# A change to a kernel

A Trainium2 kernel in Tile. Each change is traced through the code before it is run; then its result is given, and at the end why.

## The inputs

From the reference program:

~~~python
kernel_name = 'mk_macaron_d1_jaxref_r8_043eac'
_drawn_inputs = setup_inputs
def setup_inputs(seed: int=0):
    np.random.seed(seed)
    _w = jnp.asarray
    def _L0_attn_setup():
        import jax, jax.numpy as jnp
        import numpy as np
        from jax import lax
        N_EMBD = 128
        N_HEAD = 16
        HEAD_DIM = N_EMBD // N_HEAD
        EPS = 1e-06
        B, T = (4, 256)
        def _feature_map(x):
            return jax.nn.elu(x) + 1.0
        key = jax.random.key(seed)
        ks = jax.random.split(key, 5)
        scale = 1.0 / np.sqrt(N_EMBD)
        return {'x': jax.random.normal(ks[0], (B, T, N_EMBD), jnp.float32), 'W_attn': jax.random.normal(ks[1], (N_EMBD, 3 * N_EMBD), jnp.float32) * scale, 'b_attn': jax.random.normal(ks[2], (3 * N_EMBD,), jnp.float32) * 0.01, 'W_proj': jax.random.normal(ks[3], (N_EMBD, N_EMBD), jnp.float32) * scale, 'b_proj': jax.random.normal(ks[4], (N_EMBD,), jnp.float32) * 0.01}
    _L0_attn_in = _L0_attn_setup()
    def _L0_ffn_setup():
        import jax, jax.numpy as jnp
        import numpy as np
        B, S = (4, 64)
        H = 128
        I = 352
        E = 8
        K = 2
        IS = 176
        key = jax.random.key(seed)
        ks = jax.random.split(key, 8)
        def init(k, shape, fan_in):
            return (jax.random.normal(k, shape, jnp.float32) / np.sqrt(fan_in)).astype(jnp.float32)
        return {'hidden_states': jax.random.normal(ks[0], (B, S, H), jnp.float32), 'gate_w': init(ks[1], (H, E), H), 'Wg': init(ks[2], (E, H, I), H), 'Wu': init(ks[3], (E, H, I), H), 'Wd': init(ks[4], (E, I, H), I), 'Sg': init(ks[5], (H, IS), H), 'Su': init(ks[6], (H, IS), H), 'Sd': init(ks[7], (IS, H), IS)}
    _L0_ffn_in = _L0_ffn_setup()
    _d = {'L0_attn_x': _L0_attn_in['x'], 'L0_attn_W_attn': _L0_attn_in['W_attn'], 'L0_attn_b_attn': _L0_attn_in['b_attn'], 'L0_attn_W_proj': _L0_attn_in['W_proj'], 'L0_attn_b_proj': _L0_attn_in['b_proj'], 'L0_ffn_gate_w': _L0_ffn_in['gate_w'], 'L0_ffn_Wg': _L0_ffn_in['Wg'], 'L0_ffn_Wu': _L0_ffn_in['Wu'], 'L0_ffn_Wd': _L0_ffn_in['Wd'], 'L0_ffn_Sg': _L0_ffn_in['Sg'], 'L0_ffn_Su': _L0_ffn_in['Su'], 'L0_ffn_Sd': _L0_ffn_in['Sd']}
    _x0 = _d['L0_attn_x']
    _d['L0_attn_x'] = jax.random.normal(jax.random.fold_in(jax.random.key(seed), 1), (32, 256, 128), dtype=_x0.dtype)
    del _x0
    return _d
def setup_inputs(seed=0):
    import zlib
    import numpy as np
    out = dict(_drawn_inputs(seed))
    spreads = {}
    factors = {'L0_attn_b_attn': 3.526, 'L0_attn_b_proj': 3.795}
    for name, (base, spread) in spreads.items():
        noise = np.random.default_rng([zlib.crc32(name.encode()), seed]).standard_normal(out[name].shape)
        drawn = base * np.exp(spread * noise) if base else spread * noise
        out[name] = jnp.asarray(drawn.astype(out[name].dtype))
    for name, factor in factors.items():
        out[name] = (out[name] * factor).astype(out[name].dtype)
    return out
~~~

## The kernel

This version passes the check below. Parts that the changes do not touch are left out, as marked.

~~~python
import math
from contextlib import ExitStack
import concourse.bass as bass
import concourse.tile as tile
from concourse import mybir
from concourse._compat import with_exitstack
from concourse.ap import dram_disjoint_views
from concourse.bass import ds
from concourse.masks import make_identity, make_upper_triangular
FP = mybir.dt.float32
FR = mybir.dt.float32r
BF = mybir.dt.bfloat16
I32 = mybir.dt.int32
U32 = mybir.dt.uint32
AF = mybir.ActivationFunctionType
ALU = mybir.AluOpType
AX = mybir.AxisListType
P = 128
LN_EPS = 1e-5
DEN_EPS = 1e-6
N_HEAD = 16
HD = 8
E = 8
NT = 4
GROUPS = ((2, 0), (3, 0), (3, 0), (4, 2), (2, 3), (2, 3), (0, 4), (0, 2), (0, 2))
TAIL = True
XQ = 2
START = 3
WAFTER = 2
WPOOL = 3
PREP = 0
TAGS = {"gu": "gu", "e": "e", "o": "o"}
BANKS = {"gu": 2, "e": 2, "o": 4}
NEWTON = True
CAPS = {"ffn": 2, "attn": 2, "hi": 2, "ex": 1, "sh": 1, "y": 1, "pk": 2}
BUFS = {"x0": 3, "x1": 4, "x2": 3, "xn": 1, "xr": 3, "pk": 2, "kv": 2, "hT": 3, "hi": 2, "hTe": 3}
WIDTH = {"W": 1, "M": 4, "A": 2, "F": 2, "E": 1}
RATE = (1.1, 1.0, 0.9)
XR_ACT = False
@with_exitstack
def kernel_body(
    ctx: ExitStack,
    tc: tile.TileContext,
    x: bass.AP,
    w_attn: bass.AP,
    b_attn: bass.AP,
    w_proj: bass.AP,
    b_proj: bass.AP,
    gate_w: bass.AP,
# ... lines 50 to 56 left out
    groups=GROUPS,
):
    nc = tc.nc
    B, T, C = x.shape
    I = wg.shape[2]
    IS = sg.shape[1]
    NB = B // 2
    assert C == P and T == 2 * P and N_HEAD * HD == C and wg.shape[0] == E
    sizes = [sum(g) for g in groups]
    group_of = {}
    for f in range(2):
        order = [i for i, g in enumerate(groups) for _ in range(g[f])]
        assert len(order) == NB
        group_of.update({(f, n): i for n, i in enumerate(order)})
    assert max(sizes) <= 8
    K3 = 118
    CH = (0, 117, 234)
    KS = (117, 117, 118)
    ISH = IS // 2
    NW = 2 * IS + E
    CR = C + 1
    xv = x.rearrange("b (p s) d -> p b s d", s=2)
    ov = out.rearrange("b (p s) d -> p b s d", s=2)
    const = ctx.enter_context(tc.tile_pool(name="const", bufs=1))
    work = ctx.enter_context(tc.tile_pool(name="work", bufs=2))
    small = ctx.enter_context(tc.tile_pool(name="small", bufs=3))
    ps = ctx.enter_context(tc.tile_pool(name="ps", bufs=8, space=bass.MemoryType.PSUM))
    marks = {"pe": [], "sp": [], "fill": [], "act": []}
    def load_register(engine, key, back, ap, max_val, min_val=0):
        with ExitStack() as s:
            if len(marks[key]) >= back:
                s.enter_context(tc.issue_after(marks[key][-back]))
            return engine.value_load(ap, min_val=min_val, max_val=max_val)
    def psum(name, tag="o"):
        return ps.tile([P, 512], FP, tag=TAGS[tag], name=name, bufs=BANKS[TAGS[tag]])
    xd = [nc.dram_tensor(f"xd{f}", (NB, P, NT, C), FP, kind="Internal").ap() for f in range(2)]
    X = {}
    def load_x(n, stage):
        X[n] = work.tile([P, NT, C], FP, tag=f"x{stage}", name=f"x{stage}_{n}", bufs=BUFS[f"x{stage}"])
        if stage == 0:
            nc.sync.dma_start(
                X[n].rearrange("p (b s) d -> p b s d", s=2), xv[:, 2 * n : 2 * n + 2]
            )
        else:
            nc.sync.dma_start(X[n], xd[stage - 1][n])
    for n in range(BUFS["x0"]):
        load_x(n, 0)
    sh0 = work.tile([P, NW], FP, tag="qkv", name="sh0")
    nc.scalar.dma_start(sh0[:, 0:IS], sg)
    nc.scalar.dma_start(sh0[:, IS : 2 * IS], su)
    nc.scalar.dma_start(sh0[:, 2 * IS : NW], gate_w)
    sd_sb = const.tile([ISH, 2, C], FP, tag="sd", name="sd_sb")
    nc.scalar.dma_start(sd_sb, sd.rearrange("(c p) h -> p c h", c=2))
    ident = const.tile([P, P], FP, tag="ident", name="ident")
    make_identity(nc, ident)
    striu = const.tile([P, P], FP, tag="striu", name="striu")
    make_upper_triangular(nc, striu, val=1.0, diag=False)
    striu_b = const.tile([P, P], BF, tag="striu_b", name="striu_b")
    nc.vector.tensor_copy(striu_b, striu)
    ones_b = const.tile([P, P], BF, tag="ones_b", name="ones_b")
    nc.vector.memset(ones_b, 1.0)
    neg_half = const.tile([P, NT], FP, tag="nhalf", name="neg_half")
    nc.gpsimd.memset(neg_half, -0.5)
    NJX = 2 * NT * max(sizes) + E - 1
    iota_i = const.tile([P, NJX], I32, tag="iota_i", name="iota_i")
    nc.gpsimd.iota(iota_i, pattern=[[1, NJX]], base=0, channel_multiplier=0)
    iota = const.tile([P, NJX], FP, tag="iota", name="iota")
    nc.vector.tensor_copy(iota, iota_i)
    iota128 = const.tile([P, NJX], FP, tag="iota128", name="iota128")
    nc.vector.tensor_scalar_mul(iota128, iota, float(P))
    part_i = const.tile([P, 1], I32, tag="part_i", name="part_i")
    nc.gpsimd.iota(part_i, pattern=[[0, 1]], base=0, channel_multiplier=1)
    part_iota = const.tile([P, 1], FP, tag="part_iota", name="part_iota")
    nc.vector.tensor_copy(part_iota, part_i)
    part_iota128 = const.tile([P, 1], FP, tag="part_iota128", name="part_iota128")
    nc.vector.tensor_scalar_mul(part_iota128, part_iota, float(P))
    tri8 = const.tile([P, E, E], FP, tag="tri8", name="tri8")
    nc.vector.tensor_tensor(
        tri8,
        iota[:, 0:E].unsqueeze(2).to_broadcast([P, E, E]),
        iota[:, 0:E].unsqueeze(1).to_broadcast([P, E, E]),
        ALU.is_ge,
    )
    zero = const.tile([P, CR], FP, tag="zero", name="zero")
    nc.gpsimd.memset(zero, 0.0)
    one_row_f = work.tile([33, P], FP, tag="sv", name="one_row_f", bufs=1)
    nc.vector.memset(one_row_f, 1.0)
    one_row = const.tile([33, P], FR, tag="one_row", name="one_row")
    nc.vector.tensor_copy(one_row, one_row_f)
    capoff = {}
    for g in sorted(set(sizes)):
        caps = (NT * g + 1) * P
        t = const.tile([P, E], BF, tag=f"capoff{g}", name=f"capoff{g}")
        nc.vector.tensor_scalar_mul(t, iota[:, 0:E], float(caps // P))
        capoff[g] = t
    def split(hi, lo, src, engine=None):
        (engine.tensor_copy if engine else nc.scalar.copy)(hi, src)
        (engine or nc.vector).tensor_tensor(lo, src, hi, ALU.subtract)
    sh_hi = const.tile([P, NW], FR, tag="sh_hi", name="sh_hi")
    sh_lo = const.tile([P, NW], FR, tag="sh_lo", name="sh_lo")
    split(sh_hi, sh_lo, sh0)
    W_hi = const.tile([P, E, 2 * I], FR, tag="W_hi", name="W_hi")
    W_lo = const.tile([P, E, 2 * I], FR, tag="W_lo", name="W_lo")
    wd_sb = const.tile([K3, E, 3, C], FP, tag="wd", name="wd_sb")
    wa_hi = const.tile([P, 3 * C], FR, tag="wa_hi", name="wa_hi")
    wa_lo = const.tile([P, 3 * C], FR, tag="wa_lo", name="wa_lo")
    ba = const.tile([33, 3 * C], FR, tag="ba", name="ba")
    bp = const.tile([33, C], FR, tag="bp", name="bp")
    wp_sb = const.tile([P, C], FP, tag="wp", name="wp_sb")
    w0 = []
    for tag, bufs, n in (
        ("prod", 1, 1), ("kv", 2, 1), ("kv", 2, 1), ("pk", 2, 1), ("pk", 2, 1), ("ex", 1, 1), ("qkv", 2, 2)
    ):
        t = work.tile([P, n, 2 * I], FP, tag=tag, name=f"w0_{len(w0)}", bufs=bufs)
        w0 += [t[:, i, :] for i in range(n)]
    def load_weights():
        for e in range(E):
            nc.sync.dma_start(w0[e][:, 0:I], wg[e])
            nc.sync.dma_start(w0[e][:, I : 2 * I], wu[e])
        for c in range(3):
            nc.sync.dma_start(
                wd_sb[0 : KS[c], :, c, :],
                wd[:, CH[c] : CH[c] + KS[c], :].rearrange("e p h -> p e h"),
            )
        nc.sync.dma_start(wp_sb, w_proj)
    def prep_weights():
        load_weights()
        wa = work.tile([P, 3 * C], FP, tag="hi_e", name="w0_attn")
        nc.sync.dma_start(wa, w_attn)
        b0 = work.tile([33, 3 * C], FP, tag="lo_e", name="b0")
        p0 = work.tile([33, C], FP, tag="y_b", name="p0", bufs=1)
        for r in (0, 32):
            nc.sync.dma_start(b0[r : r + 1, :], b_attn.unsqueeze(0))
            nc.sync.dma_start(p0[r : r + 1, :], b_proj.unsqueeze(0))
        for e in range(E):
            if e < WPOOL:
                split(W_hi[:, e, :], W_lo[:, e, :], w0[e], nc.gpsimd)
                continue
            while len(marks["act"]) < WAFTER + e - WPOOL:
                yield 0, 0, 0.5
            with tc.issue_after(marks["act"][-1]):
                split(W_hi[:, e, :], W_lo[:, e, :], w0[e])
            yield 0, 1.0, 0.5
        split(wa_hi, wa_lo, wa)
        yield 0, 1.0, 4.0
        bz = work.tile([33, 3 * C], FP, tag="hi_e", name="bz")
        nc.vector.memset(bz, 0.0)
        nc.vector.tensor_copy(ba, bz)
        nc.vector.tensor_copy(ba[0:1, :], b0[0:1, :])
        bh = work.tile([33, 3 * C], FR, tag="lo_e", name="bh")
        nc.vector.tensor_copy(bh[32:33, :], b0[32:33, :])
        nc.vector.tensor_tensor(ba[32:33, :], b0[32:33, :], bh[32:33, :], ALU.subtract)
        nc.vector.tensor_copy(bp, bz[:, 0:C])
        nc.vector.tensor_copy(bp[0:1, :], p0[0:1, :])
        nc.vector.tensor_copy(bh[32:33, 0:C], p0[32:33, :])
        nc.vector.tensor_tensor(bp[32:33, :], p0[32:33, :], bh[32:33, 0:C], ALU.subtract)
        yield 0, 1.0, 4.0
# ... lines 214 to 216 left out
    def acquire(*keys):
        while any(live[k] >= (CAPS[k] if done or k != "ffn" else BUFS["xr"]) for k in keys):
            yield 0, 0, 0.25
        for k in keys:
            live[k] += 1
    def release(*keys):
        for k in keys:
            live[k] -= 1
    def layernorm(xt, name, xn):
        st = small.tile([P, NT, 6], FP, tag="st", name=f"st_{name}")
        mv = small.tile([P, NT, 2], FP, tag="mv", name=f"mv_{name}")
# ... lines 228 to 230 left out
        ve = small.tile([P, NT], FP, tag="ve", name=f"ve_{name}")
        nc.vector.tensor_scalar_add(ve, mv[:, :, 1], LN_EPS)
        rstd = small.tile([P, NT], FP, tag="rstd", name=f"rstd_{name}")
        if NEWTON:
# ... lines 235 to 237 left out
            t = small.tile([P, NT], FP, tag="nt", name=f"nt_{name}")
# ... lines 239 to 245 left out
        shift = small.tile([P, NT], FP, tag="shift", name=f"shift_{name}")
# ... lines 247 to 256 left out
    def transposed_split(src, name, tag):
        pt = psum(f"pt_{name}")
        for j in range(NT):
            nc.tensor.transpose(pt[:, j * P : (j + 1) * P], src[:, j, :], ident)
        hi = work.tile([P, NT, P], FR, tag=f"hi_{tag}", name=f"hi_{name}", bufs=BUFS["hi"])
        lo = work.tile([P, NT, P], FR, tag=f"lo_{tag}", name=f"lo_{name}", bufs=BUFS["hi"])
        split(hi.rearrange("p j d -> p (j d)"), lo.rearrange("p j d -> p (j d)"), pt)
        return hi, lo
    def matmul3(dst, hi, lo, w_hi, w_lo, start=True):
        nc.tensor.matmul(dst, hi, w_hi, start=start, stop=False)
        nc.tensor.matmul(dst, hi, w_lo, start=False, stop=False)
        nc.tensor.matmul(dst, lo, w_hi, start=False, stop=True)
    class Group:
        def __init__(self, number, n):
            self.n = self.left = n
            self.slot = {}
            self.name = f"{number}"
            nt = NT * self.n
            self.caps = (nt + 1) * P
            self.nj = 2 * nt + E - 1
            rows = E * self.caps + E * P
            self.xs = nc.dram_tensor(f"xs{self.name}", (rows, CR), FP, kind="Internal").ap()
            self.views = dram_disjoint_views(self.xs, 2 * nt + E + 1)
            self.ys = nc.dram_tensor(
                f"ys{self.name}", (self.nj, P, C), FP, kind="Internal"
            ).ap()
            def own(shape, dt, tag):
                return const.tile(shape, dt, tag=tag + self.name, name=tag + self.name)
            self.oh = own([P, nt, 2, E], BF, "oh")
            self.pos = own([P, nt, 2], I32, "pos")
            self.cpos = own([P, nt, 2], I32, "cpos")
            self.eri = own([P, 2], I32, "eri")
            self.runs = own([P, self.n, E], BF, "run")
            nc.sync.dma_start(self.views[2 * nt + E][E * self.caps : rows].rearrange(
                "(k p) d -> p k d", p=P), zero.unsqueeze(1).to_broadcast([P, E, CR]))
    def ffn_head(G, f, n):
        name = f"a{f}_{n}"
        xt = X[n]
        yield from acquire("ffn")
        xr = work.tile([P, 2, NT, CR], FP, tag="xr", name=f"xr_{name}", bufs=BUFS["xr"])
        xn = xr[:, 0, :, 0:C]
        yield from layernorm(xt, name, xn)
        yield from acquire("hi")
        hi, lo = transposed_split(xn, name, "a")
        xr_copy = nc.scalar.copy if XR_ACT else nc.vector.tensor_copy
        xr_copy(xr[:, 1, :, 0:C], xn)
        yield 0.43, 1.0, 1.8
        v8 = small.tile([P, NT, 8], FP, tag="v8", name=f"v8_{name}")
        i8 = small.tile([P, NT, 8], U32, tag="i8", name=f"i8_{name}")
        hT, hh = [], []
        yield from acquire("sh")
        for j in range(NT):
            ph = psum(f"ph_{name}_{j}")
            matmul3(ph[:, 0:NW], hi[:, j, :], lo[:, j, :], sh_hi, sh_lo)
            s = work.tile([P, IS], FP, tag="s_sh", name=f"s_{name}_{j}")
# ... lines 312 to 314 left out
            h = work.tile([P, IS], FP, tag="h_sh", name=f"h_{name}_{j}", bufs=4)
# ... lines 316 to 319 left out
        for i in range(0, NT, 2):
# ... lines 321 to 327 left out
            t = work.tile([ISH, 2, 2, P], FP, tag="hT_sh", name=f"hT_{name}_{i}", bufs=BUFS["hT"])
# ... lines 329 to 333 left out
        idx = small.tile([P, NT, 2], FP, tag="idx", name=f"idx_{name}")
        nc.vector.tensor_copy(idx, i8[:, :, 0:2])
        gap = small.tile([P, NT], FP, tag="gap", name=f"gap_{name}")
        nc.vector.tensor_tensor(gap, v8[:, :, 1], v8[:, :, 0], ALU.subtract)
        th = small.tile([P, NT], FP, tag="th", name=f"th_{name}")
# ... lines 339 to 348 left out
        m = small.tile([P, NT, E], BF, tag="m", name=f"m_{name}")
# ... lines 350 to 358 left out
        before = G.runs[:, slot - 1, :] if not first else None
# ... lines 360 to 374 left out
        with nc.allow_low_precision("counts up to the tiles of a group"):
            if first:
                nc.vector.tensor_reduce(run, m.rearrange("p j e -> p e j"), AX.X, ALU.add)
            else:
                rs = small.tile([P, E], BF, tag="rs", name=f"rs_{name}")
                nc.vector.tensor_reduce(rs, m.rearrange("p j e -> p e j"), AX.X, ALU.add)
                nc.vector.tensor_tensor(run, rs, before, ALU.add)
        rk = small.tile([P, NT, 2, E], FP, tag="rk", name=f"rk_{name}")
        nc.vector.tensor_tensor(rk, prv.unsqueeze(2).to_broadcast([P, NT, 2, E]), oh, ALU.mult)
        rf = small.tile([P, NT, 2], FP, tag="rf", name=f"rf_{name}")
        nc.vector.tensor_reduce(rf, rk, AX.X, ALU.add)
        nc.vector.tensor_copy(G.pos[:, t0 : t0 + NT, :], rf)
        for k, a in enumerate((-0.25, 0.25)):
            nc.vector.tensor_scalar(xr[:, k, :, C], th, a, 0.25, ALU.mult, ALU.add)
        yield 0.1, 0.9, 1.5
        for j in range(NT):
            for k in range(2):
                nc.gpsimd.indirect_dma_start(
                    out=G.views[2 * (t0 + j) + k],
                    out_offset=bass.IndirectOffsetOnAxis(
                        ap=G.pos[:, t0 + j, k : k + 1], axis=0
                    ),
                    in_=xr[:, k, j, :],
                    in_offset=None,
                )
        py = psum(f"py_{name}")
        for j in range(NT):
            for c in range(2):
                nc.tensor.matmul(
                    py[:, j * C : (j + 1) * C],
                    hT[j // 2][:, j % 2, c, :],
                    sd_sb[:, c, :],
                    start=c == 0,
                    stop=c == 1,
                )
        xf = xt.rearrange("p j d -> p (j d)")
        nc.vector.scalar_tensor_tensor(xf, py, 0.5, xf, ALU.mult, ALU.add)
        nc.sync.dma_start(xd[f][n], X.pop(n))
        release("ffn")
        yield 1.7, 0.6, 10.0
        G.left -= 1
        if not G.left:
            yield from group_end(G)
    def group_end(G):
        name = G.name
        nt = NT * G.n
        pc = psum(f"pc_{name}")
        nc.tensor.matmul(pc[:, 0:E], ones_b, G.runs[:, G.n - 1, :], start=True, stop=True)
        cnt = small.tile([P, E], FP, tag="cnt", name=f"cnt_{name}")
        nc.vector.tensor_copy(cnt, pc[:, 0:E])
        zp_f = small.tile([P, E], FP, tag="zp_f", name=f"zp_f{name}")
        nc.vector.scalar_tensor_tensor(
            zp_f, iota[:, 0:E], float(G.caps), cnt, ALU.mult, ALU.add
        )
        zp = small.tile([P, E], I32, tag="zp", name=f"zp_{name}")
        nc.vector.tensor_copy(zp, zp_f)
        for e in range(E):
            r = load_register(
                nc.sync, "fill", 8, zp[0:1, e : e + 1], e * G.caps + nt * P, e * G.caps
            )
            d = nc.sync.dma_start(G.views[2 * nt + e][ds(r, P), :], zero)
            marks["fill"].append(d.ins)
        big = work.tile([P, E, nt], FP, tag="ex", name=f"big1_{name}", bufs=1)
        nc.vector.tensor_tensor(
            big,
            cnt.unsqueeze(2).to_broadcast([P, E, nt]),
            iota128[:, 0:nt].unsqueeze(1).to_broadcast([P, E, nt]),
            ALU.is_gt,
        )
        ne = small.tile([P, E], FP, tag="ne", name=f"ne_{name}")
        nc.vector.tensor_reduce(ne, big, AX.X, ALU.add)
        cm = small.tile([P, E, E], FP, tag="cm", name=f"cm_{name}")
        nc.vector.tensor_tensor(cm, tri8, ne.unsqueeze(1).to_broadcast([P, E, E]), ALU.mult)
        cum = small.tile([P, E], FP, tag="cum", name=f"cum_{name}")
        nc.vector.tensor_reduce(cum, cm, AX.X, ALU.add)
        past = small.tile([P, E], FP, tag="past", name=f"past_{name}")
        nc.vector.tensor_scalar(past, cum, part_iota, None, ALU.is_le)
        er = small.tile([P, 2], FP, tag="er", name=f"er_{name}")
        nc.vector.tensor_reduce(er[:, 0:1], past, AX.X, ALU.add)
        step = small.tile([P, E], FP, tag="step", name=f"step_{name}")
# ... lines 455 to 457 left out
        nc.vector.tensor_tensor(er[:, 1:2], er[:, 1:2], part_iota128, ALU.add)
        nc.vector.tensor_scalar_min(er[:, 0:1], er[:, 0:1], float(E - 1))
        nc.vector.tensor_copy(G.eri, er)
        yield 0.1, 2.0, 2.0
        dl = small.tile([P, E], FP, tag="dl", name=f"dl_{name}")
        nc.vector.tensor_tensor(dl, cum, ne, ALU.subtract)
        nc.vector.tensor_scalar_mul(dl, dl, float(P))
        dl2 = small.tile([P, E], FP, tag="dl2", name=f"dl2_{name}")
        nc.vector.scalar_tensor_tensor(
            dl2, iota[:, 0:E], -float(G.caps), dl, ALU.mult, ALU.add
        )
        q = work.tile([P, nt, 2, E], FP, tag="ex", name=f"q_{name}", bufs=1)
        nc.vector.tensor_tensor(
            q,
            G.oh,
            dl2.unsqueeze(1).unsqueeze(1).to_broadcast([P, nt, 2, E]),
            ALU.mult,
        )
        qr = small.tile([P, nt, 2], FP, tag="qr", name=f"qr_{name}", bufs=1)
        nc.vector.tensor_reduce(qr, q, AX.X, ALU.add)
        pf = small.tile([P, nt, 2], FP, tag="pf", name=f"pf_{name}", bufs=1)
        nc.vector.tensor_copy(pf, G.pos)
# ... lines 480 to 482 left out
    def experts(G):
        name = G.name
        nj = G.nj
        quads = [list(range(q, min(q + 4, nj))) for q in range(0, nj, 4)]
        loaded, prepped = {}, {}
        def load(q):
            xq = work.tile([P, 4, CR], FP, tag="xq", name=f"xq_{name}_{q}", bufs=2)
            for i, j in enumerate(quads[q]):
                r = load_register(
                    nc.sync, "sp", 8, G.eri[j : j + 1, 1:2], E * G.caps + (E - 1) * P
                )
                d = nc.sync.dma_start(xq[:, i, :], G.xs[ds(r, P), :])
                marks["sp"].append(d.ins)
            loaded[q] = xq
        def prep(q):
            js = quads[q]
            xq = loaded.pop(q)
            w = len(js) * P
            pt = psum(f"ptq_{name}_{q}", "o" if TAIL and alone else "e")
            for i in range(len(js)):
                nc.tensor.transpose(pt[:, i * P : (i + 1) * P], xq[:, i, 0:C], ident)
            hi = work.tile([P, 4, P], FR, tag="hi_e", name=f"hiq_{name}_{q}")
            lo = work.tile([P, 4, P], FR, tag="lo_e", name=f"loq_{name}_{q}")
            split(
                hi.rearrange("p j d -> p (j d)")[:, 0:w],
                lo.rearrange("p j d -> p (j d)")[:, 0:w],
                pt[:, 0:w],
            )
            p = small.tile([P, 4], FP, tag="pq", name=f"pq_{name}_{q}")
            nc.vector.tensor_copy(p[:, 0 : len(js)], xq[:, 0 : len(js), C])
            prepped[q] = (hi, lo, p)
        hs, hTs, regs, yqs = {}, {}, {}, {}
        def gate_up(j):
            q, i = divmod(j, 4)
            hi, lo, _ = prepped[q]
            ev = load_register(nc.tensor, "pe", 3, G.eri[j : j + 1, 0:1], E - 1)
            regs[j] = ev
            tag = "o" if TAIL and alone and j % 2 else "gu"
            pg = psum(f"pg_{name}_{j}", tag)
            pu = psum(f"pu_{name}_{j}", tag)
            matmul3(
                pg[:, 0:I], hi[:, i, :], lo[:, i, :],
                W_hi[:, ds(ev, 1), 0:I], W_lo[:, ds(ev, 1), 0:I],
            )
            matmul3(
                pu[:, 0:I], hi[:, i, :], lo[:, i, :],
                W_hi[:, ds(ev, 1), I : 2 * I], W_lo[:, ds(ev, 1), I : 2 * I],
            )
            s = work.tile([P, I], FP, tag="s_e", name=f"s_{name}_{j}")
            nc.scalar.activation(s, pg[:, 0:I], AF.Silu)
            h = work.tile([P, I], FP, tag="h_e", name=f"h_{name}_{j}")
            nc.vector.tensor_tensor(h, s, pu[:, 0:I], ALU.mult)
            hs[j] = h
        def turn(j):
            h = hs.pop(j)
            pth = psum(f"pth_{name}_{j}", "e")
            for c in range(3):
                nc.tensor.transpose(
                    pth[0:K3, c * P : (c + 1) * P], h[:, CH[c] : CH[c] + K3], ident
                )
            hT = work.tile([K3, 3, P], FP, tag="hT_e", name=f"hT_{name}_{j}", bufs=BUFS["hTe"])
            nc.scalar.copy(hT.rearrange("p c d -> p (c d)"), pth[0:K3, 0 : 3 * P])
            hTs[j] = hT, pth
        def down(j):
            q, i = divmod(j, 4)
            js = quads[q]
            if i == 0:
                yqs[q] = work.tile([P, 4, C], FP, tag="yq", name=f"yq_{name}_{q}")
            p = prepped[q][2]
            hT, pth = hTs.pop(j)
            py = pth[:, 3 * P : 4 * P]
            ev = regs.pop(j)
            for c in range(3):
                mm = nc.tensor.matmul(
                    py,
                    hT[0 : KS[c], c, :],
                    wd_sb[0 : KS[c], ds(ev, 1), c, :],
                    start=c == 0,
                    stop=c == 2,
                )
            marks["pe"].append(mm.ins)
            yq = yqs[q]
            nc.scalar.activation(
                yq[:, i, :], py, AF.Copy, scale=p[:, i : i + 1]
            )
            if j == js[-1]:
                nc.sync.dma_start(
                    G.ys[js[0] : js[0] + len(js)].rearrange("j p d -> p j d"),
                    yq[:, 0 : len(js), :],
                )
        for q in range(XQ):
# ... lines 574 to 589 left out
    def combine(G, f, n, last):
        t0 = NT * G.slot[f, n]
        ysf = G.ys.rearrange("j p d -> (j p) d")
        xt = X[n]
        for k in range(2):
            for j in range(NT):
                nc.gpsimd.indirect_dma_start(
                    out=xt[:, j, :],
                    out_offset=None,
                    in_=ysf,
                    in_offset=bass.IndirectOffsetOnAxis(
                        ap=G.cpos[:, t0 + j, k : k + 1], axis=0
                    ),
                    compute_op=ALU.add,
                )
        yield 0, 0, 13.0
        if last:
            nc.sync.dma_start(
                ov[:, 2 * n : 2 * n + 2], xt.rearrange("p (b s) d -> p b s d", s=2)
            )
            yield 0, 0, 1.0
    def attention(n):
        name = f"b{n}"
        xt = X[n]
        yield from acquire("attn")
        xn = work.tile([P, NT, C], FP, tag="xn", name=f"xn_{name}", bufs=BUFS["xn"])
        yield from layernorm(xt, name, xn)
        yield from acquire("hi", "ex")
        hi, lo = transposed_split(xn, name, "a")
        yield 0.43, 0.6, 1.8
        qkv = work.tile([P, NT, 3 * C], FP, tag="qkv", name=f"qkv_{name}")
        ex = work.tile([P, NT, 2 * C], FP, tag="ex", name=f"ex_{name}", bufs=1)
        for j in range(NT):
            pq = psum(f"pq_{name}_{j}")
            nc.tensor.matmul(pq[:, 0 : 3 * C], one_row, ba, start=True, stop=False)
            matmul3(pq[:, 0 : 3 * C], hi[:, j, :], lo[:, j, :], wa_hi, wa_lo, start=False)
            nc.scalar.copy(qkv[:, j, :], pq[:, 0 : 3 * C])
            nc.scalar.activation(ex[:, j, :], pq[:, 0 : 2 * C], AF.Relu, scale=-1.0)
            yield 0.65, 0, 0.5 if j < NT - 1 else 1.5
        release("hi")
        nc.scalar.activation(ex, ex, AF.Exp, scale=-1.0)
        qk = qkv[:, :, 0 : 2 * C]
        nc.vector.scalar_tensor_tensor(qk, qk, 0.0, ex, ALU.max, ALU.add)
        release("ex")
        yield 0, 1.2, 4.0
        yield from acquire("y", "pk")
        HH = N_HEAD
        y = work.tile([P, NT, HH, HD], FP, tag="y_b", name=f"y_{name}", bufs=1)
        def heads(t, j, part):
            return t[:, j, part * C : (part + 1) * C].rearrange("p (h i) -> p h i", i=HD)
        def own_scores(b):
            je, jo = 2 * b, 2 * b + 1
            qq = work.tile([P, 3, HH, HD], FP, tag="qq", name=f"qq_{name}_{b}")
            for i, (a, c) in enumerate(((je, je), (jo, je), (jo, jo))):
                nc.gpsimd.tensor_tensor(qq[:, i], heads(qk, a, 0), heads(qk, c, 1), ALU.mult)
            return qq
        def sums(b):
            je, jo = 2 * b, 2 * b + 1
            kv = work.tile([P, 8 * C], FP, tag="kv", name=f"kv_{name}_{b}", bufs=BUFS["kv"])
            pk = work.tile([P, 9 * C], FP, tag="pk", name=f"pk_{name}_{b}", bufs=BUFS["pk"])
# ... lines 650 to 664 left out
        for b in range(2):
            je, jo = 2 * b, 2 * b + 1
            pk = pks[b]
            nd = work.tile([P, 2, HH, HD + 1], FP, tag="nd", name=f"nd_{name}_{b}")
            for part in range(3):
                pS = psum(f"pS_{name}_{b}_{part}")
                w = 512 if part < 2 else C
                nc.tensor.matmul(
                    pS[:, 0:w], striu, pk[:, part * 512 : part * 512 + w], start=True, stop=True
                )
                prod = work.tile([P, 2, w], FP, tag="prod", name=f"prod_{name}_{b}_{part}", bufs=1)
                hs = slice(part * HH // 2, (part + 1) * HH // 2) if part < 2 else slice(0, HH)
                for s, j in enumerate((je, jo)):
                    q = heads(qk, j, 0)
                    if part < 2:
                        nc.vector.tensor_tensor(
                            prod[:, s].rearrange("p (h j i) -> p h j i", j=HD, i=HD),
                            pS.rearrange("p (h j i) -> p h j i", j=HD, i=HD),
                            q[:, hs, :].unsqueeze(2).to_broadcast([P, HH // 2, HD, HD]),
                            ALU.mult,
                        )
# ... lines 686 to 713 left out
            sv = work.tile([P, 3, HH, HD + 1], FP, tag="sv", name=f"sv_{name}_{b}", bufs=1)
# ... lines 715 to 724 left out
            rden = small.tile([P, 2, HH], FP, tag="rden", name=f"rden_{name}_{b}")
            nc.vector.tensor_scalar_add(rden, nd[:, :, :, HD], DEN_EPS)
            nc.vector.reciprocal(rden, rden)
            nc.vector.tensor_tensor(
                y[:, je : jo + 1],
                nd[:, :, :, 0:HD],
                rden.unsqueeze(3).to_broadcast([P, 2, HH, HD]),
                ALU.mult,
            )
            release("pk")
            yield 0, 1.8, 1.0
        pyt = psum(f"pyt_{name}")
        for j in range(NT):
            nc.tensor.transpose(
                pyt[:, j * P : (j + 1) * P], y[:, j].rearrange("p h i -> p (h i)"), ident
            )
        yT = work.tile([P, NT, P], FP, tag="y_b", name=f"yT_{name}", bufs=1)
        nc.scalar.copy(yT.rearrange("p j d -> p (j d)"), pyt)
        yield 0.43, 0, 1.0
        po = psum(f"po_{name}")
        nc.tensor.matmul(
            po.rearrange("p (j d) -> p j d", j=NT),
            one_row,
            bp.unsqueeze(1).to_broadcast([33, NT, C]),
            start=True,
            stop=False,
        )
# ... lines 752 to 759 left out
    Gs = {}
    def group(f, n):
        i = group_of[f, n]
        if i not in Gs:
            Gs[i] = Group(i, sizes[i])
        return Gs[i]
    def head_block(n):
        G = group(0, n)
        if n >= BUFS["x0"]:
            load_x(n, 0)
        yield 0, 0, 3.0
        yield from ffn_head(G, 0, n)
    def middle_block(n):
        G = group(1, n)
        load_x(n, 1)
        yield from combine(group(0, n), 0, n, False)
        yield from attention(n)
        yield from ffn_head(G, 1, n)
    def final_block(n):
        load_x(n, 2)
        yield from combine(group(1, n), 1, n, True)
    lanes = {
        "W": [("W", 0, lambda n: prep_weights())],
        "M": [("M", n, middle_block) for n in range(NB)],
        "A": [("A", n, head_block) for n in range(NB)],
        "F": [("F", n, final_block) for n in range(NB)],
        "E": [("E", i, lambda i: experts(Gs[i])) for i in range(len(groups))],
    }
    active = []
    now = dve = 0.0
    def ready_at(kind, n):
        if kind in "MF":
            return done.get(("E", group_of["MF".index(kind), n]), math.inf)
        if kind == "E":
            return done.get(("route", n), math.inf)
        return 0.0
# ... lines 796 to 831 left out
_INS = [
# ... lines 833 to 845 left out
_OUTS = [((32, 256, 128), "float32")]
def kernel(**inputs):
# ... lines 848 to 854 left out
    for name in _INS:
        a = _np.ascontiguousarray(inputs[name])
        arrays[f"in_{name}_dram"] = a
        args.append(
            nc.dram_tensor(
# ... lines 860 to 862 left out
    for i, (shape, dtype) in enumerate(_OUTS):
        dt = _mybir.dt.from_np(_np.dtype(dtype))
        args.append(nc.dram_tensor(f"out_{i}_dram", shape, dt, kind="ExternalOutput").ap())
# ... lines 866 to 871 left out
~~~

## The check

Each version is built for the chip and then run in the instruction-level simulator with its race detector on. The run must end, and the outputs must be finite and agree with the reference within bounds. A version can fail by a data race, a semaphore race, a deadlock, NaN or inf, wrong values, a read of memory that it has not written, or a refusal by the build. The simulator fills memory that was never written with NaN and refuses most reads of bytes that still belong to an earlier tile. Tile gives a tile its slot at its first write; tiles of one tag take their slots in the order in which the code first writes them, while other ready work may be reordered; a deadlock over slots is found when the kernel is built.

## Change 1, to the kernel above

~~~diff
--- before.py
+++ after.py
@@ -28,12 +28,13 @@
 START = 3
 WAFTER = 2
 WPOOL = 3
+GSTEP = 4
 PREP = 0
 TAGS = {"gu": "gu", "e": "e", "o": "o"}
 BANKS = {"gu": 2, "e": 2, "o": 4}
 NEWTON = True
 CAPS = {"ffn": 2, "attn": 2, "hi": 2, "ex": 1, "sh": 1, "y": 1, "pk": 2}
-BUFS = {"x0": 3, "x1": 4, "x2": 3, "xn": 1, "xr": 3, "pk": 2, "kv": 2, "hT": 3, "hi": 2, "hTe": 3}
+BUFS = {"x0": 3, "x1": 4, "x2": 3, "xn": 1, "xr": 3, "pk": 2, "kv": 2, "hT": 3, "hi": 2, "hTe": 3, "prod": 1, "ex": 1, "qkv": 2, "y": 1}
 WIDTH = {"W": 1, "M": 4, "A": 2, "F": 2, "E": 1}
 RATE = (1.1, 1.0, 0.9)
 XR_ACT = False
@@ -74,7 +75,11 @@
     KS = (117, 117, 118)
     ISH = IS // 2
     NW = 2 * IS + E
-    CR = C + 1
+    CR = C + 2
+    assert groups[-1][0] == 0
+    LAST = len(groups) - 1
+    TAILN = groups[-1][1]
+    TROWS = TAILN * NT * P
     xv = x.rearrange("b (p s) d -> p b s d", s=2)
     ov = out.rearrange("b (p s) d -> p b s d", s=2)
     const = ctx.enter_context(tc.tile_pool(name="const", bufs=1))
@@ -101,7 +106,7 @@
             nc.sync.dma_start(X[n], xd[stage - 1][n])
     for n in range(BUFS["x0"]):
         load_x(n, 0)
-    sh0 = work.tile([P, NW], FP, tag="qkv", name="sh0")
+    sh0 = work.tile([P, NW], FP, tag="qkv", name="sh0", bufs=BUFS["qkv"])
     nc.scalar.dma_start(sh0[:, 0:IS], sg)
     nc.scalar.dma_start(sh0[:, IS : 2 * IS], su)
     nc.scalar.dma_start(sh0[:, 2 * IS : NW], gate_w)
@@ -130,6 +135,8 @@
     nc.vector.tensor_copy(part_iota, part_i)
     part_iota128 = const.tile([P, 1], FP, tag="part_iota128", name="part_iota128")
     nc.vector.tensor_scalar_mul(part_iota128, part_iota, float(P))
+    part_iota4 = const.tile([P, 1], FP, tag="part_iota4", name="part_iota4")
+    nc.vector.tensor_scalar_mul(part_iota4, part_iota, float(NT))
     tri8 = const.tile([P, E, E], FP, tag="tri8", name="tri8")
     nc.vector.tensor_tensor(
         tri8,
@@ -143,6 +150,14 @@
     nc.vector.memset(one_row_f, 1.0)
     one_row = const.tile([33, P], FR, tag="one_row", name="one_row")
     nc.vector.tensor_copy(one_row, one_row_f)
+    nc.vector.tensor_scalar_add(zero[:, C + 1 : CR], part_iota, float(TROWS))
+    place = const.tile([P, NT], FP, tag="place", name="place")
+    nc.vector.tensor_scalar(
+        place, iota[:, 0:NT], part_iota4, None, ALU.add
+    )
+    acc = [
+        nc.dram_tensor(f"acc{i}", (TROWS + P, C), FP, kind="Internal").ap() for i in range(2)
+    ]
     capoff = {}
     for g in sorted(set(sizes)):
         caps = (NT * g + 1) * P
@@ -164,10 +179,10 @@
     bp = const.tile([33, C], FR, tag="bp", name="bp")
     wp_sb = const.tile([P, C], FP, tag="wp", name="wp_sb")
     w0 = []
-    for tag, bufs, n in (
-        ("prod", 1, 1), ("kv", 2, 1), ("kv", 2, 1), ("pk", 2, 1), ("pk", 2, 1), ("ex", 1, 1), ("qkv", 2, 2)
+    for tag, n in (
+        ("prod", 1), ("kv", 1), ("kv", 1), ("pk", 1), ("pk", 1), ("ex", 1), ("qkv", 2)
     ):
-        t = work.tile([P, n, 2 * I], FP, tag=tag, name=f"w0_{len(w0)}", bufs=bufs)
+        t = work.tile([P, n, 2 * I], FP, tag=tag, name=f"w0_{len(w0)}", bufs=BUFS[tag])
         w0 += [t[:, i, :] for i in range(n)]
     def load_weights():
         for e in range(E):
@@ -184,7 +199,7 @@
         wa = work.tile([P, 3 * C], FP, tag="hi_e", name="w0_attn")
         nc.sync.dma_start(wa, w_attn)
         b0 = work.tile([33, 3 * C], FP, tag="lo_e", name="b0")
-        p0 = work.tile([33, C], FP, tag="y_b", name="p0", bufs=1)
+        p0 = work.tile([33, C], FP, tag="y_b", name="p0", bufs=BUFS["y"])
         for r in (0, 32):
             nc.sync.dma_start(b0[r : r + 1, :], b_attn.unsqueeze(0))
             nc.sync.dma_start(p0[r : r + 1, :], b_proj.unsqueeze(0))
@@ -268,6 +283,7 @@
         nc.tensor.matmul(dst, lo, w_hi, start=False, stop=True)
     class Group:
         def __init__(self, number, n):
+            self.number = number
             self.n = self.left = n
             self.slot = {}
             self.name = f"{number}"
@@ -275,7 +291,8 @@
             self.caps = (nt + 1) * P
             self.nj = 2 * nt + E - 1
             rows = E * self.caps + E * P
-            self.xs = nc.dram_tensor(f"xs{self.name}", (rows, CR), FP, kind="Internal").ap()
+            w = self.width = CR if number == LAST else C + 1
+            self.xs = nc.dram_tensor(f"xs{self.name}", (rows, w), FP, kind="Internal").ap()
             self.views = dram_disjoint_views(self.xs, 2 * nt + E + 1)
             self.ys = nc.dram_tensor(
                 f"ys{self.name}", (self.nj, P, C), FP, kind="Internal"
@@ -287,8 +304,18 @@
             self.cpos = own([P, nt, 2], I32, "cpos")
             self.eri = own([P, 2], I32, "eri")
             self.runs = own([P, self.n, E], BF, "run")
+            if number == LAST:
+                nc.sync.dma_start(
+                    acc[1][0:TROWS].rearrange("(k p) d -> p k d", p=P),
+                    zero[:, 0:C].unsqueeze(1).to_broadcast([P, TAILN * NT, C]),
+                )
+                for a in acc:
+                    nc.sync.dma_start(a[TROWS : TROWS + P], zero[:, 0:C])
             nc.sync.dma_start(self.views[2 * nt + E][E * self.caps : rows].rearrange(
-                "(k p) d -> p k d", p=P), zero.unsqueeze(1).to_broadcast([P, E, CR]))
+                "(k p) d -> p k d", p=P), zero[:, 0:w].unsqueeze(1).to_broadcast([P, E, w]))
+    def block_of(a, n):
+        b = n - (NB - TAILN)
+        return a[b * NT * P : (b + 1) * NT * P].rearrange("(p j) d -> p j d", j=NT)
     def ffn_head(G, f, n):
         name = f"a{f}_{n}"
         xt = X[n]
@@ -384,6 +411,13 @@
         rf = small.tile([P, NT, 2], FP, tag="rf", name=f"rf_{name}")
         nc.vector.tensor_reduce(rf, rk, AX.X, ALU.add)
         nc.vector.tensor_copy(G.pos[:, t0 : t0 + NT, :], rf)
+        if G.number == LAST:
+            b = n - (NB - TAILN)
+            nc.vector.tensor_scalar_add(
+                xr[:, :, :, C + 1],
+                place.unsqueeze(1).to_broadcast([P, 2, NT]),
+                float(b * NT * P),
+            )
         for k, a in enumerate((-0.25, 0.25)):
             nc.vector.tensor_scalar(xr[:, k, :, C], th, a, 0.25, ALU.mult, ALU.add)
         yield 0.1, 0.9, 1.5
@@ -394,7 +428,7 @@
                     out_offset=bass.IndirectOffsetOnAxis(
                         ap=G.pos[:, t0 + j, k : k + 1], axis=0
                     ),
-                    in_=xr[:, k, j, :],
+                    in_=xr[:, k, j, 0 : G.width],
                     in_offset=None,
                 )
         py = psum(f"py_{name}")
@@ -409,7 +443,10 @@
                 )
         xf = xt.rearrange("p j d -> p (j d)")
         nc.vector.scalar_tensor_tensor(xf, py, 0.5, xf, ALU.mult, ALU.add)
-        nc.sync.dma_start(xd[f][n], X.pop(n))
+        if G.number < LAST:
+            nc.sync.dma_start(xd[f][n], X.pop(n))
+        else:
+            nc.sync.dma_start(block_of(acc[0], n), X.pop(n))
         release("ffn")
         yield 1.7, 0.6, 10.0
         G.left -= 1
@@ -432,9 +469,9 @@
             r = load_register(
                 nc.sync, "fill", 8, zp[0:1, e : e + 1], e * G.caps + nt * P, e * G.caps
             )
-            d = nc.sync.dma_start(G.views[2 * nt + e][ds(r, P), :], zero)
+            d = nc.sync.dma_start(G.views[2 * nt + e][ds(r, P), :], zero[:, 0 : G.width])
             marks["fill"].append(d.ins)
-        big = work.tile([P, E, nt], FP, tag="ex", name=f"big1_{name}", bufs=1)
+        big = work.tile([P, E, nt], FP, tag="ex", name=f"big1_{name}", bufs=BUFS["ex"])
         nc.vector.tensor_tensor(
             big,
             cnt.unsqueeze(2).to_broadcast([P, E, nt]),
@@ -466,7 +503,7 @@
         nc.vector.scalar_tensor_tensor(
             dl2, iota[:, 0:E], -float(G.caps), dl, ALU.mult, ALU.add
         )
-        q = work.tile([P, nt, 2, E], FP, tag="ex", name=f"q_{name}", bufs=1)
+        q = work.tile([P, nt, 2, E], FP, tag="ex", name=f"q_{name}", bufs=BUFS["ex"])
         nc.vector.tensor_tensor(
             q,
             G.oh,
@@ -491,7 +528,7 @@
                 r = load_register(
                     nc.sync, "sp", 8, G.eri[j : j + 1, 1:2], E * G.caps + (E - 1) * P
                 )
-                d = nc.sync.dma_start(xq[:, i, :], G.xs[ds(r, P), :])
+                d = nc.sync.dma_start(xq[:, i, 0 : G.width], G.xs[ds(r, P), :])
                 marks["sp"].append(d.ins)
             loaded[q] = xq
         def prep(q):
@@ -510,11 +547,15 @@
             )
             p = small.tile([P, 4], FP, tag="pq", name=f"pq_{name}_{q}")
             nc.vector.tensor_copy(p[:, 0 : len(js)], xq[:, 0 : len(js), C])
-            prepped[q] = (hi, lo, p)
+            at = None
+            if G.number == LAST:
+                at = small.tile([P, 4], I32, tag="at", name=f"at_{name}_{q}")
+                nc.vector.tensor_copy(at[:, 0 : len(js)], xq[:, 0 : len(js), C + 1])
+            prepped[q] = (hi, lo, p, at)
         hs, hTs, regs, yqs = {}, {}, {}, {}
         def gate_up(j):
             q, i = divmod(j, 4)
-            hi, lo, _ = prepped[q]
+            hi, lo = prepped[q][0:2]
             ev = load_register(nc.tensor, "pe", 3, G.eri[j : j + 1, 0:1], E - 1)
             regs[j] = ev
             tag = "o" if TAIL and alone and j % 2 else "gu"
@@ -548,7 +589,7 @@
             js = quads[q]
             if i == 0:
                 yqs[q] = work.tile([P, 4, C], FP, tag="yq", name=f"yq_{name}_{q}")
-            p = prepped[q][2]
+            p, at = prepped[q][2:]
             hT, pth = hTs.pop(j)
             py = pth[:, 3 * P : 4 * P]
             ev = regs.pop(j)
@@ -565,7 +606,15 @@
             nc.scalar.activation(
                 yq[:, i, :], py, AF.Copy, scale=p[:, i : i + 1]
             )
-            if j == js[-1]:
+            if G.number == LAST:
+                nc.gpsimd.indirect_dma_start(
+                    out=acc[j % 2],
+                    out_offset=bass.IndirectOffsetOnAxis(ap=at[:, i : i + 1], axis=0),
+                    in_=yq[:, i, :],
+                    in_offset=None,
+                    compute_op=ALU.add,
+                )
+            elif j == js[-1]:
                 nc.sync.dma_start(
                     G.ys[js[0] : js[0] + len(js)].rearrange("j p d -> p j d"),
                     yq[:, 0 : len(js), :],
@@ -602,7 +651,9 @@
                     ),
                     compute_op=ALU.add,
                 )
-        yield 0, 0, 13.0
+                if j % GSTEP == GSTEP - 1:
+                    yield 0, 0, 1.2 * GSTEP
+        yield 0, 0, 13.0 - 9.6
         if last:
             nc.sync.dma_start(
                 ov[:, 2 * n : 2 * n + 2], xt.rearrange("p (b s) d -> p b s d", s=2)
@@ -617,8 +668,8 @@
         yield from acquire("hi", "ex")
         hi, lo = transposed_split(xn, name, "a")
         yield 0.43, 0.6, 1.8
-        qkv = work.tile([P, NT, 3 * C], FP, tag="qkv", name=f"qkv_{name}")
-        ex = work.tile([P, NT, 2 * C], FP, tag="ex", name=f"ex_{name}", bufs=1)
+        qkv = work.tile([P, NT, 3 * C], FP, tag="qkv", name=f"qkv_{name}", bufs=BUFS["qkv"])
+        ex = work.tile([P, NT, 2 * C], FP, tag="ex", name=f"ex_{name}", bufs=BUFS["ex"])
         for j in range(NT):
             pq = psum(f"pq_{name}_{j}")
             nc.tensor.matmul(pq[:, 0 : 3 * C], one_row, ba, start=True, stop=False)
@@ -634,7 +685,7 @@
         yield 0, 1.2, 4.0
         yield from acquire("y", "pk")
         HH = N_HEAD
-        y = work.tile([P, NT, HH, HD], FP, tag="y_b", name=f"y_{name}", bufs=1)
+        y = work.tile([P, NT, HH, HD], FP, tag="y_b", name=f"y_{name}", bufs=BUFS["y"])
         def heads(t, j, part):
             return t[:, j, part * C : (part + 1) * C].rearrange("p (h i) -> p h i", i=HD)
         def own_scores(b):
@@ -672,7 +723,7 @@
                 nc.tensor.matmul(
                     pS[:, 0:w], striu, pk[:, part * 512 : part * 512 + w], start=True, stop=True
                 )
-                prod = work.tile([P, 2, w], FP, tag="prod", name=f"prod_{name}_{b}_{part}", bufs=1)
+                prod = work.tile([P, 2, w], FP, tag="prod", name=f"prod_{name}_{b}_{part}", bufs=BUFS["prod"])
                 hs = slice(part * HH // 2, (part + 1) * HH // 2) if part < 2 else slice(0, HH)
                 for s, j in enumerate((je, jo)):
                     q = heads(qk, j, 0)
@@ -738,7 +789,7 @@
             nc.tensor.transpose(
                 pyt[:, j * P : (j + 1) * P], y[:, j].rearrange("p h i -> p (h i)"), ident
             )
-        yT = work.tile([P, NT, P], FP, tag="y_b", name=f"yT_{name}", bufs=1)
+        yT = work.tile([P, NT, P], FP, tag="y_b", name=f"yT_{name}", bufs=BUFS["y"])
         nc.scalar.copy(yT.rearrange("p j d -> p (j d)"), pyt)
         yield 0.43, 0, 1.0
         po = psum(f"po_{name}")
@@ -776,8 +827,21 @@
         yield from attention(n)
         yield from ffn_head(G, 1, n)
     def final_block(n):
-        load_x(n, 2)
-        yield from combine(group(1, n), 1, n, True)
+        if group_of[1, n] < LAST:
+            load_x(n, 2)
+            yield from combine(group(1, n), 1, n, True)
+            return
+        t = [
+            work.tile([P, NT, C], FP, tag=f"x{i}", name=f"t{i}_{n}", bufs=BUFS[f"x{i}"])
+            for i in range(2)
+        ]
+        for i in range(2):
+            nc.sync.dma_start(t[i], block_of(acc[i], n))
+        nc.vector.tensor_tensor(t[0], t[0], t[1], ALU.add)
+        nc.sync.dma_start(
+            ov[:, 2 * n : 2 * n + 2], t[0].rearrange("p (b s) d -> p b s d", s=2)
+        )
+        yield 0, 0.6, 3.0
     lanes = {
         "W": [("W", 0, lambda n: prep_weights())],
         "M": [("M", n, middle_block) for n in range(NB)],
~~~

### Trace

1. The hunks, in order.
- `GSTEP = 4`. `BUFS` gains prod 1, ex 1, qkv 2, y 1.
- `CR` goes from 129 to 130. LAST = 8, TAILN = 2, TROWS = 2·4·128 = 1024.
- `sh0`, `w0`, `p0`, `big`, `q`, `qkv`, `ex`, `y`, `prod` and `yT` take bufs from `BUFS`.
- New const tiles are `part_iota4` and `place`. Column 129 of `zero` is rewritten. There are two DRAM tensors `acc[i]` of (1152, 128).
- `Group`: `width` is 130 for LAST and 129 otherwise. `acc[1][0:1024]` and both trash blocks `[1024:1152]` are zeroed. `block_of` is new.
- `ffn_head`: writes `xr` column 129, scatters `0:G.width`, and for LAST stores the residual into `acc[0]`.
- `group_end`: the fill uses `zero[:, 0:G.width]`.
- `experts`: loads `0:G.width`, adds the I32 tile `at`, and for LAST scatter-adds into `acc[j % 2]` instead of storing to `ys`.
- `combine`: extra yields.
- `final_block`: for LAST sums `acc[0] + acc[1]` in tiles of tags x0 and x1.

2. Buffer counts. The old counts were prod 1, kv 2, pk 2, ex 1, qkv 2, y_b 1, with 2 the pool default for qkv. The new dictionary gives the same numbers, so no slot count moves.

3. Membership of the last group. The second column of GROUPS is 0,0,0,2,3,3,4,2,2, which sums to 16 = NB. For f = 1, group 8 holds n = 14 and 15. `b = n - (NB - TAILN)` gives 0 and 1. `groups[-1][0] == 0` holds, so no f = 0 block reaches the LAST branches. For this group nt = 8, caps = 1152 and nj = 23.

4. Index arithmetic. `place[p, j] = j + 4p`, plus `b*512`. `block_of` views rows as "(p j) d" with j = 4, so the row is b·512 + 4p + j.
- Token (b=0, p=0, j=0) maps to row 0.
- Token (b=1, p=127, j=3) maps to 512 + 508 + 3 = 1023, below TROWS.
- Padding rows carry `zero[p, 129] = p + 1024`, rows 1024 to 1151, inside the 1152 rows.
All values are exact in fp32 and convert exactly to I32 in `at`. The residual store, the scatter and the final load agree on the layout.

5. Operand legality. `tensor_scalar(place, iota[:, 0:NT], part_iota4, None, ALU.add)` has one SBUF tensor and an fp32 `[P, 1]` pointer scalar, both starting at partition 0. The write to `xr[:, :, :, C + 1]` is fp32 at a 520-byte step with a broadcast source. The accumulating scatter is issued from GpSimd, the queue that the Trainium skill, "DMA: Bandwidth & Descriptors", names for accumulate. Source and destination are both fp32.

6. First writers.
- `zero`: the memset covers all 130 columns on GpSimd, then VectorE rewrites column 129 of the same tile. Tile orders that pair.
- `xr` column 129 is written only for LAST. Other groups scatter `0:129` and never read it.
- `xq` column 129 is loaded and read only for LAST. `prep` reads `0:C` and `C` otherwise.
- `acc[0][0:1024]` is written by the two `block_of(acc[0], n)` stores in `ffn_head`. Both are traced before `group_end(G)` runs, and experts start only after `done[("route", n)]`.
- `acc[1]` and both trash blocks are zeroed in `Group.__init__`.
No row of `acc` is accumulated onto before it is written under the name `acc[i]`.

7. Are indices unique within one scatter? The Trainium skill, "DMA: Bandwidth & Descriptors", says that a repeated destination index in one indirect DMA keeps only one addend. One expert tile j holds rows of one expert, and a token's two choices are different experts, so real tokens appear once per tile. A partly filled tile starts at a multiple of 128 in its expert's region. The fill writes `G.views[2*nt+e][ds(r, P)]` with r = e·caps + cnt, so fill row r + p carries index 1024 + p. With cnt = 300, tile 2 holds rows 256–299 real and rows 300–383 padding with indices 1024–1107, all distinct and none a token row. An unused tile reads the trailing E·P region, where "(k p)" gives index 1024 + p on row p. A 128-row window of it is a permutation. The line forming `step` is left out, so the exact window is not traced; the register bound `E * G.caps + (E - 1) * P` keeps it inside `xs`. Padding rows have gate column 128 = 0 and zero input, so they add 0.

8. Can two accumulates touch the same rows at once? The same page warns that an accumulate beside another access of the same bytes can lose a write. Tiles j = 0, 2, …, 22 hit `acc[0]` and j = 1, …, 21 hit `acc[1]`. A token whose two experts land on tiles of equal parity is added twice into one tensor, and trash rows repeat across tiles. Each scatter names the whole tensor, `out=acc[j % 2]`, and no `dram_disjoint_views` is taken of `acc`. `xs` needs such views precisely to free its scatters from one another. Tile therefore sees a write-after-write on one tensor and places the wait on completion between successive scatters, and between the stores of step 6 and the first scatter. Opposite parities go to different tensors and share no bytes.

9. Final sum. Per token the result is residual + 0.5·shared in `acc[0]`, plus both gated expert outputs spread over the two tensors. This matches the old `xd` plus two gathered adds, up to summation order. The loads of `block_of(acc[i], n)` are traced after `done[("E", 8)]` and read tensors that the scatters wrote by name. The removed `ys` store is read only by `combine`, which LAST now skips, and `middle_block` calls it on f = 0 groups only.

10. Slots in the tail. `t0` and `t1` take x0 (3 bufs) and x1 (4 bufs). By then every head block and middle block has likely stored and popped its `X[n]`, since group 8's experts follow blocks 14 and 15. Two final blocks need two slots of each tag. `at` has 3 bufs, as `pq` does, is written in the same place and read in the same `down(j)`. Its release waits on scatters that depend on `yq`, on `at` itself and on earlier writes to `acc`. `yq` (2 bufs) is released after its quad's scatters (four, or three in the last quad), with no cycle back to `prep`.

11. New yields in `combine`. They fall at j = 3 for each k, so other lanes interleave between the two gather rounds. `X[n]` is allocated and first written by `load_x` before the yield, and `combine` holds no other tile. The order of first writes across lanes shifts. The scheduler loop, `step`, and parts of `ffn_head`, `attention`, `experts`, `group_end`, `layernorm` and `sums` are left out, so the new interleaving is not traced. The printed `acquire` caps are unchanged.

12. Space per partition grows little: `xr` 32 B × 3, `xq` 16 B × 2, `zero` 4 B, plus `place`, `part_iota4` and three `at` slots, a few hundred bytes with padding. The total cannot be formed from the printed lines.

13. Forecast. No printed line gives a certain fault. The riskiest new access is the accumulating scatter into `acc[j % 2]`. It is closed by naming the whole tensor as `out`, which orders the scatters, and by `zero[:, C + 1 : CR] = part_iota + TROWS`, which keeps padding indices unique and in bounds. Remaining risks are a slot deadlock from the shifted interleaving and a tight SBUF, both only possible. The version is expected to pass.

Verdict before the run: it passes the check (chance of passing: 70 in 100).

### Result

The version passed the check.

## Why change 1 passed

A near version read memory that it had not written, or went out of bounds:

~~~text
RuntimeError: Attempt to read data for sbuf tensor xr_a0_0_195 (id: 63) accessed memory that's partially uninitialized
~~~

From that version to this one (the hunks that bear on the fault; 12 others are left out):

~~~diff
--- before.py
+++ after.py
@@ -291,5 +292,6 @@
             self.nj = 2 * nt + E - 1
             rows = E * self.caps + E * P
-            self.xs = nc.dram_tensor(f"xs{self.name}", (rows, CR), FP, kind="Internal").ap()
+            w = self.width = CR if number == LAST else C + 1
+            self.xs = nc.dram_tensor(f"xs{self.name}", (rows, w), FP, kind="Internal").ap()
             self.views = dram_disjoint_views(self.xs, 2 * nt + E + 1)
             self.ys = nc.dram_tensor(
@@ -311,5 +313,5 @@
                     nc.sync.dma_start(a[TROWS : TROWS + P], zero[:, 0:C])
             nc.sync.dma_start(self.views[2 * nt + E][E * self.caps : rows].rearrange(
-                "(k p) d -> p k d", p=P), zero.unsqueeze(1).to_broadcast([P, E, CR]))
+                "(k p) d -> p k d", p=P), zero[:, 0:w].unsqueeze(1).to_broadcast([P, E, w]))
     def block_of(a, n):
         b = n - (NB - TAILN)
@@ -427,5 +429,5 @@
                         ap=G.pos[:, t0 + j, k : k + 1], axis=0
                     ),
-                    in_=xr[:, k, j, :],
+                    in_=xr[:, k, j, 0 : G.width],
                     in_offset=None,
                 )
@@ -468,7 +470,7 @@
                 nc.sync, "fill", 8, zp[0:1, e : e + 1], e * G.caps + nt * P, e * G.caps
             )
-            d = nc.sync.dma_start(G.views[2 * nt + e][ds(r, P), :], zero)
+            d = nc.sync.dma_start(G.views[2 * nt + e][ds(r, P), :], zero[:, 0 : G.width])
             marks["fill"].append(d.ins)
-        big = work.tile([P, E, nt], FP, tag="ex", name=f"big1_{name}", bufs=1)
+        big = work.tile([P, E, nt], FP, tag="ex", name=f"big1_{name}", bufs=BUFS["ex"])
         nc.vector.tensor_tensor(
             big,
@@ -527,5 +529,5 @@
                     nc.sync, "sp", 8, G.eri[j : j + 1, 1:2], E * G.caps + (E - 1) * P
                 )
-                d = nc.sync.dma_start(xq[:, i, :], G.xs[ds(r, P), :])
+                d = nc.sync.dma_start(xq[:, i, 0 : G.width], G.xs[ds(r, P), :])
                 marks["sp"].append(d.ins)
             loaded[q] = xq
~~~

The weakest place is the new column. `CR = C + 2` makes `xr` 130 wide for every group, but column `C + 1` = 129 is written only under `if G.number == LAST:`. The layernorm and `xr_copy` fill `0:C`, and `xr[:, k, :, C]` fills column 128.

The simulator's rule decides the case: a DMA's read of unwritten SBUF bytes is refused. In the near version the scatter reads `in_=xr[:, k, j, :]`, all 130 columns. The message names `xr_a0_0_195` as "partially uninitialized". That is `xr` for f = 0, n = 0, in group 0, where column 129 has no writer. The message does not name the instruction. The scatter is the only printed read that covers that column, and narrowing it is the only change to an access of `xr` in the hunks shown. The same line stands in the original kernel, where `CR = C + 1` made all 129 columns written.

This version sets `w = self.width = CR if number == LAST else C + 1` and reads `xr[:, k, j, 0 : G.width]`, so groups 0 to 7 move 129 columns. `xs`, the zero fills and the `xq` load use the same width. On a chip the stray column would likely be harmless, since only `LAST` uses it (not run).

The trace in hindsight. The forecast was right. Step 6 decided it: column 129 of `xr` is written only for LAST, and other groups scatter `0:129`. The near run shows that this slice is needed.

Step 7 rested on the left-out `step` lines for the window of unused tiles. Step 11 left the new interleaving untraced, and step 12 could not form the space total. Step 8 inferred the ordering of the scatters from `out=acc[j % 2]` naming the whole tensor.

The pass settles the slot deadlock and SBUF doubts, and shows no race or wrong value in the simulator for these inputs. It settles nothing about the chip.

To carry over. When a tile gains a column that only one branch writes, check every full-width read such as `[..., :]` in the other branches. When the scatter is narrowed per branch, as here, narrow the DRAM tensor, its fills and its loads to the same per-branch width.
